# A change to a kernel

A Trainium2 kernel in raw Bass. Each change is traced through the code before it is run; then its result is given, and at the end why.

## The inputs

From the reference program:

~~~python
kernel_name = 'mk_conv_seq_d2_conv_nchw512_6e242d'
~~~

The reference program's inputs, by name, type and shape:

~~~text
x: float32 [2, 512, 48, 48]
L0_conv_gn_w: float32 [512]
L0_conv_gn_b: float32 [512]
L0_conv_qkv_w: float32 [1536, 512]
L0_conv_qkv_b: float32 [1536]
L0_conv_proj_w: float32 [512, 512]
L0_conv_proj_b: float32 [512]
L1_conv_Wq: float32 [576, 512]
L1_conv_Wk: float32 [576, 512]
L1_conv_Wv: float32 [512, 512]
L1_conv_Wout: float32 [512, 512]
L1_conv_bout: float32 [512]
~~~

## The kernel

This version passes the check below. Parts that the changes do not touch are left out, as marked.

~~~python
from contextlib import ExitStack
import concourse.bass as bass
from concourse import mybir
F32 = mybir.dt.float32
F32R = mybir.dt.float32r
ALU = mybir.AluOpType
ACT = mybir.ActivationFunctionType
AX = mybir.AxisListType
P = 128
B, C, HW = 2, 512, 48 * 48
T = B * HW
CT = C // P
D = 64
PAIRS = C // (2 * D)
GROUP = C // 32
CH = 384
NCH = T // CH
TT = CH // P
KT = HW // P
JB = HW // CH
KC = KT // 3
SLOTS = 2 * KC
NB = B * PAIRS * JB
SCALE = float(D) ** -0.5
GN_EPS = 1e-5
SHIFT_DVE = 208
EXP_LAG = 8
PV_LAG = SLOTS + 5
PV_COUNTS = [2, 2, 2, 2, 1, 2, 1, 1, 2, 1, 1, 1]
PV_TILES = [list(range(sum(PV_COUNTS[:v]), sum(PV_COUNTS[:v + 1]))) for v in range(SLOTS)]
DEN_AT = SLOTS - KT // 2
LAST_USE = [max(max(v for v in range(SLOTS) if set(PV_TILES[v]) & {3 * c, 3 * c + 1, 3 * c + 2}),
                DEN_AT + (3 * c + 2) // 2) for c in range(KC)]
INVERT_AT = [0, 1, 2, 4, 5, 6]
PARTS = len(INVERT_AT)
def is_block(t, *numbers):
    return isinstance(t, int) and t in numbers
def sb_(ctx, nc, name, shape, dt=F32):
    return ctx.enter_context(nc.sbuf_tensor(name, shape, dt))
def group_norm_stage(nc, x_sb, par, gmat, x_d):
    with ExitStack() as ctx:
# ... lines 42 to 48 left out
        aa = sb_(ctx, nc, "gn_scale", [P, B * CT])
        bb = sb_(ctx, nc, "gn_shift", [P, B * CT])
        pm = ctx.enter_context(nc.psum_tensor("gn_mean", [P, 512], F32))
        pv = ctx.enter_context(nc.psum_tensor("gn_pvar", [P, 512], F32))
        x_in = [ctx.enter_context(nc.semaphore(f"x_in{n}")) for n in range(B * CT)]
        stats = ctx.enter_context(nc.semaphore("stats"))
        mean_mm = ctx.enter_context(nc.semaphore("mean_mm"))
        var_mm = ctx.enter_context(nc.semaphore("var_mm"))
        dev_done = ctx.enter_context(nc.semaphore("dev_done"))
        var_done = ctx.enter_context(nc.semaphore("var_done"))
        root_done = ctx.enter_context(nc.semaphore("root_done"))
        step = ctx.enter_context(nc.semaphore("gn_step"))
        block = ctx.enter_context(nc.Block())
        N = B * CT
        @block.sync
        def _(sp):
            for n in range(N):
                b, c = divmod(n, CT)
                sp.dma_start(x_sb[:, c, b * HW:(b + 1) * HW],
                             x_d[c * P:(c + 1) * P, b * HW:(b + 1) * HW]).then_inc(x_in[n], 16)
        @block.tensor
        def _(pe):
            pe.wait_ge(stats, N)
            nc.tensor.matmul(pm[:, 0:N], gmat[:, :], mv[:, :, 0], start=True, stop=True).then_inc(mean_mm, 1)
            pe.wait_ge(dev_done, 1)
            nc.tensor.matmul(pv[:, 0:N], gmat[:, :], vv[:, :], start=True, stop=True).then_inc(var_mm, 1)
        @block.scalar
        def _(act):
            act.wait_ge(var_done, 1)
            nc.scalar.activation(sd[:, :], vv[:, :], ACT.Sqrt).then_inc(root_done, 1)
        @block.vector
        def _(dve):
            done = [0]
            def then(ins):
                done[0] += 1
                ins.then_inc(step, 1)
                return done[0]
            for n in range(N):
# ... lines 87 to 110 left out
            k = then(nc.vector.tensor_scalar(tmp[:, :], tmp[:, :], -0.5, 1.5, ALU.mult, ALU.add))
            dve.wait_ge(step, k)
            k = then(nc.vector.tensor_tensor(rs[:, :], rs[:, :], tmp[:, :], ALU.mult))
            dve.wait_ge(step, k)
            for b in range(B):
                s = slice(b * CT, (b + 1) * CT)
                k = then(nc.vector.tensor_tensor(aa[:, s], rs[:, s], par["gn_w"], ALU.mult))
            dve.wait_ge(step, k)
            k = then(nc.vector.tensor_tensor(tmp[:, :], aa[:, :], pm[:, 0:N], ALU.mult))
            dve.wait_ge(step, k)
            for b in range(B):
                s = slice(b * CT, (b + 1) * CT)
                k = then(nc.vector.tensor_tensor(bb[:, s], par["gn_b"], tmp[:, s], ALU.subtract))
            dve.wait_ge(step, k)
            for n in range(N):
                b, c = divmod(n, CT)
                xs = x_sb[:, c, b * HW:(b + 1) * HW]
                nc.vector.tensor_scalar(xs, xs, aa[:, n:n + 1], bb[:, n:n + 1], ALU.mult, ALU.add)
def load_stage(nc, loads):
    with ExitStack() as ctx:
        loaded = ctx.enter_context(nc.semaphore("const_loaded"))
        block = ctx.enter_context(nc.Block())
        @block.sync
        def _(sp):
            for dst, src in loads:
                sp.dma_start(dst, src).then_inc(loaded, 16)
            sp.wait_ge(loaded, 16 * len(loads))
def chunk_stage(nc, name, psum, bufs, src=None, out_proj=None, qkv=None):
    with ExitStack() as ctx:
        def sem(n):
            return ctx.enter_context(nc.semaphore(f"{name}_{n}"))
        xc, att, res, hl, vo = bufs["xc"], bufs["att"], bufs["res"], bufs["hl"], bufs["vo"]
        att_in = [sem(f"att_in{p}") for p in range(2)]
        res_in = [sem(f"res_in{p}") for p in range(2)]
        xc_ready = sem("xc_ready")
        out_mm = sem("out_mm")
        qk_mm = sem("qk_mm")
        v_mm = sem("v_mm")
        high_done = sem("high_done")
        low_done = sem("low_done")
        v_done = sem("v_done")
        q_stored, k_stored = sem("q_stored"), sem("k_stored")
        v_stored = [sem(f"v_stored{p}") for p in range(2)]
        x_stored = [sem(f"x_stored{p}") for p in range(2)]
        block = ctx.enter_context(nc.Block())
        MT = 2 * CT
        XR = CT if out_proj else 1
        def qk_bank(m):
            return psum[:, m % 4, 0:CH]
        def v_bank(p, tt):
            return psum[:, 4 + (TT * p + tt) % 2, 0:C]
        def out_bank(m):
            return psum[:, 6 + m % 2, 0:CH]
        @block.sync
        def _(sp):
            with sp.Fori(0, NCH // 2) as it:
                for p in range(2):
                    i = 2 * it + p
                    tok = bass.ds(i * CH, CH)
                    if out_proj:
                        sp.wait_ge(out_mm, CT * (2 * it))
                        sp.dma_start(att[p][:, :, :], out_proj["att"].rearrange("(c p) t -> p c t", p=P)[:, :, tok])\
                            .then_inc(att_in[p], 16)
                        sp.wait_ge(xc_ready, XR * (2 * it))
                        sp.dma_start(res[p][:, :, :], out_proj["res"].rearrange("(c p) t -> p c t", p=P)[:, :, tok])\
                            .then_inc(res_in[p], 16)
                for p in range(2):
                    i = 2 * it + p
                    tok = bass.ds(i * CH, CH)
                    if out_proj:
                        sp.wait_ge(xc_ready, XR * (i + 1))
                        sp.dma_start(out_proj["dst"].rearrange("(c p) t -> p c t", p=P)[:, :, tok], xc[p][:, :, :])\
                            .then_inc(x_stored[p], 16)
                    if qkv:
                        for half, stored in ((0, q_stored), (1, k_stored)):
                            sp.wait_ge(low_done, MT * i + CT * (half + 1))
                            sp.dma_start(
                                qkv["qk"].rearrange("m w p t -> p (m w) t")[:, half * MT:(half + 1) * MT, tok],
                                hl[half].rearrange("p m w t -> p (m w) t")).then_inc(stored, 16)
                        sp.wait_ge(v_done, TT * (i + 1))
                        sp.dma_start(qkv["v"][bass.ds(i * CH, CH), :].rearrange("(a p) d -> p a d", p=P),
                                     vo[p][:, :, :]).then_inc(v_stored[p], 16)
            for p in range(2):
                if out_proj:
                    sp.wait_ge(x_stored[p], 16 * (NCH // 2))
                if qkv:
                    sp.wait_ge(v_stored[p], 16 * (NCH // 2))
            if qkv:
                sp.wait_ge(q_stored, 16 * NCH)
                sp.wait_ge(k_stored, 16 * NCH)
        @block.tensor
        def _(pe):
            with pe.Fori(0, NCH // 2) as it:
                for p in range(2):
                    i = 2 * it + p
                    if out_proj:
                        pe.wait_ge(att_in[p], 16 * (it + 1))
                        for m in range(CT):
                            if m >= 2:
                                pe.wait_ge(xc_ready, XR * i + m - 1)
                            for c in range(CT):
                                mm = nc.tensor.matmul(out_bank(m), out_proj["w"][:, c, m * P:(m + 1) * P],
                                                      att[p][:, c, :], start=(c == 0), stop=(c == CT - 1))
                            mm.then_inc(out_mm, 1)
                    pe.wait_ge(xc_ready, XR * (i + 1))
                    if not qkv:
                        continue
                    for m in range(MT):
                        if m >= 4:
                            pe.wait_ge(low_done, MT * i + m - 3)
                        elif m == 0:
                            pe.wait_ge(low_done, MT * i)
                        for c in range(CT):
                            mm = nc.tensor.matmul(qk_bank(m), qkv["w"][:, c, m * P:(m + 1) * P], xc[p][:, c, :],
                                                  start=(c == 0), stop=(c == CT - 1 and not qkv["emb"]))
                        if qkv["emb"]:
                            e = qkv["emb"]
                            mm = nc.tensor.matmul(qk_bank(m), e["w"][:, m * P:(m + 1) * P],
                                                  e["x"][:, bass.ds(i * CH, CH)], start=False, stop=True)
                        mm.then_inc(qk_mm, 1)
                    for tt in range(TT):
                        if tt >= 2:
                            pe.wait_ge(v_done, TT * i + tt - 1)
                        elif tt == 0:
                            pe.wait_ge(v_done, TT * i)
                        for c in range(CT):
                            mm = nc.tensor.matmul(v_bank(p, tt), xc[p][:, c, tt * P:(tt + 1) * P], qkv["wv"][:, c, :],
                                                  start=(c == 0), stop=(c == CT - 1))
                        mm.then_inc(v_mm, 1)
        @block.scalar
        def _(act):
            if not qkv:
                return
            with act.Fori(0, NCH // 2) as it:
                for p in range(2):
                    i = 2 * it + p
                    for m in range(MT):
                        half, mm = divmod(m, CT)
                        if mm == 0:
                            act.wait_ge((q_stored, k_stored)[half], 16 * i)
                        act.wait_ge(qk_mm, MT * i + m + 1)
                        high = hl[half][:, mm, 0, :].bitcast(F32R)
                        if qkv["bias"] is not None:
                            a = nc.scalar.activation(high, qk_bank(m), ACT.Identity, bias=qkv["bias"][:, m:m + 1])
                        else:
                            a = nc.scalar.activation(high, qk_bank(m), ACT.Copy)
                        a.then_inc(high_done, 1)
        @block.vector
        def _(dve):
            with dve.Fori(0, NCH // 2) as it:
                for p in range(2):
                    i = 2 * it + p
                    if out_proj:
                        dve.wait_ge(res_in[p], 16 * (it + 1))
                        dve.wait_ge(x_stored[p], 16 * it)
                        if qkv:
                            dve.wait_ge(v_mm, TT * (2 * it))
                        for m in range(CT):
                            dve.wait_ge(out_mm, CT * i + m + 1)
                            nc.vector.scalar_tensor_tensor(
                                out=xc[p][:, m, :], in0=out_bank(m), scalar=out_proj["bias"][:, m:m + 1],
                                in1=res[p][:, m, :], op0=ALU.add, op1=ALU.add).then_inc(xc_ready, 1)
                    else:
                        dve.wait_ge(v_mm, TT * (2 * it))
                        nc.vector.tensor_copy(xc[p][:, :, :], src[:, :, bass.ds(i * CH, CH)]).then_inc(xc_ready, 1)
                    if not qkv:
                        continue
                    for m in range(MT):
                        half, mm = divmod(m, CT)
                        dve.wait_ge(high_done, MT * i + m + 1)
                        high, low = hl[half][:, mm, 0, :], hl[half][:, mm, 1, :].bitcast(F32R)
                        if qkv["bias"] is not None:
                            d = nc.vector.scalar_tensor_tensor(out=low, in0=qk_bank(m), scalar=qkv["bias"][:, m:m + 1],
                                                               in1=high, op0=ALU.add, op1=ALU.subtract)
                        else:
                            d = nc.vector.tensor_tensor(low, qk_bank(m), high, ALU.subtract)
                        d.then_inc(low_done, 1)
                    for tt in range(TT):
                        if tt == 0:
                            dve.wait_ge(v_stored[p], 16 * it)
                        dve.wait_ge(v_mm, TT * i + tt + 1)
                        if qkv["bv"] is not None:
                            d = nc.vector.tensor_tensor(vo[p][:, tt, :], v_bank(p, tt), qkv["bv"][:, :], ALU.add)
                        else:
                            d = nc.vector.tensor_copy(vo[p][:, tt, :], v_bank(p, tt))
                        d.then_inc(v_done, 1)
def attention_stage(nc, name, psum, bufs, qk_d, v_d, att_d):
    with ExitStack() as ctx:
        def sem(n):
            return ctx.enter_context(nc.semaphore(f"{name}_{n}"))
# ... lines 301 to 321 left out
        stored = [sem(f"stored{p}") for p in range(2)]
        block = ctx.enter_context(nc.Block())
        def scored_count(g):
            return SLOTS + g + 1
# ... lines 326 to 489 left out
        def _(pool):
            pool.sem_inc(pool_shifted, SLOTS)
            with pool.Fori(0, NB // 2) as it:
                for par in range(2):
                    t = 2 * it + par
                    for e in range(2):
                        u = 2 * t + e
                        pool.wait_ge(folded, 2 * (u + 1))
                        pool.wait_ge(dve_shifted, shifted_count(KC * (u - 1) - 1))
                        pool.wait_ge(pool_shifted, shifted_count(KC * (u - 1) - 1))
                        pool.sem_inc(reducing, 1)
                        nc.gpsimd.partition_all_reduce(mx[e][:, :], fold[e][:, :], P, bass.bass_isa.ReduceOp.max)\
                            .then_inc(mx_ready, 1)
                        for c in range(KC):
                            pool.wait_ge(mx_ready, u + 1)
                            pool.wait_ge(copied, SLOTS * t + KC * e + c + 1)
                            shift_part(nc.gpsimd, chunk_of(par, KC * e + c), e, SHIFT_DVE, CH)\
                                .then_inc(pool_shifted, 1)
# ... lines 508 to 568 left out
def first_scores(pe, nc, psum, kst, qst, q_in, k_in, s, scored):
# ... lines 570 to 572 left out
    for k in range(3):
        for w in range(2):
            mm = nc.tensor.matmul(psum[:, 3 * s + k, 0:CH], kst[:, 0, (3 * s + k) * P:(3 * s + k + 1) * P],
                                  qst[0][:, 2 * w, :], start=(w == 0), stop=(w == 1))
    mm.then_inc(scored, 1)
def program(nc, x, params, qkv_w, qkv_bv, proj_w, w1, w1v, w1e, wout, emb, consts, out):
    def dram(name, shape, dt=F32):
        return nc.dram_tensor(name, shape, dt, kind="Internal").ap()
    qk_d = dram("qk_scratch", (2 * CT, 2, P, T))
    v_d = dram("v_scratch", (T, C))
    att_d = dram("att_scratch", (C, T))
    h_d = dram("h_scratch", (C, T))
    with ExitStack() as ctx:
        const_sb = sb_(ctx, nc, "const_sb", [P, 32 + P + P])
        par_sb = sb_(ctx, nc, "par_sb", [P, 2 * CT + 2 * CT + CT + CT])
        ones, sel, gmat = const_sb[:, 0:32], const_sb[:, 32:32 + P], const_sb[:, 32 + P:32 + 2 * P]
        load_stage(nc, [(const_sb[:, :], consts), (par_sb[:, :], params)])
        par = {"gn_w": par_sb[:, 0:CT], "gn_b": par_sb[:, CT:2 * CT], "qkv_b": par_sb[:, 2 * CT:4 * CT],
               "proj_b": par_sb[:, 4 * CT:5 * CT], "bout": par_sb[:, 5 * CT:6 * CT]}
        def weights(w):
            return w.rearrange("(c p) n -> p c n", p=P)
        def chunk_bufs(c2, stage, out_proj, qkv):
            def two(name, shape):
                return [sb_(c2, nc, f"{name}{i}_{stage}", shape) for i in range(2)]
            return {"xc": two("xc", [P, CT, CH]),
                    "att": two("attc", [P, CT, CH]) if out_proj else None,
                    "res": two("resc", [P, CT, CH]) if out_proj else None,
                    "hl": two("hl", [P, CT, 2, CH]) if qkv else None,
                    "vo": two("vo", [P, TT, C]) if qkv else None}
        def attention(layer):
            with ExitStack() as c2:
                psum = c2.enter_context(nc.psum_tensor(f"psum_att{layer}", [P, 8, 512], F32))
                def two(name, shape, dt=F32):
                    return [sb_(c2, nc, f"{name}{i}_{layer}", shape, dt) for i in range(2)]
                bufs = {"kst": sb_(c2, nc, f"kst_{layer}", [P, 2, HW], F32R), "qst": two("qst", [P, 4, CH], F32R),
                        "vst": sb_(c2, nc, f"vst_{layer}", [P, KT, P]), "prob": two("prob", [P, 2, KT, CH]),
                        "run": two("run", [P, 3, CH]), "fold": two("fold", [P, CH]), "mx": two("mx", [P, CH]),
                        "den": sb_(c2, nc, f"den_{layer}", [P, CH]), "dsp": sb_(c2, nc, f"dsp_{layer}", [P, CH]), "pvr": sb_(c2, nc, f"pvr_{layer}", [P, CH]),
                        "rec": sb_(c2, nc, f"rec_{layer}", [P, CH]), "ob": two("ob", [P, CH]),
                        "ones": ones, "sel": sel}
                attention_stage(nc, f"att{layer}", psum, bufs, qk_d, v_d, att_d)
        with ExitStack() as c1:
            x_sb = sb_(c1, nc, "x_sb", [P, CT, T])
            wq = sb_(c1, nc, "wq0", [P, CT, 3 * C])
            bv = sb_(c1, nc, "bv0", [P, C])
            load_stage(nc, [(wq[:, :, :], weights(qkv_w)), (bv[:, :], qkv_bv.partition_broadcast(P))])
            group_norm_stage(nc, x_sb, par, gmat, x)
            psum = c1.enter_context(nc.psum_tensor("psum_0", [P, 8, 512], F32))
            chunk_stage(nc, "l0", psum, chunk_bufs(c1, "l0", False, True), src=x_sb,
                        qkv={"w": wq[:, :, 0:2 * C], "wv": wq[:, :, 2 * C:3 * C], "bias": par["qkv_b"], "bv": bv,
                             "emb": None, "qk": qk_d, "v": v_d})
        attention(0)
        with ExitStack() as c1:
# ... lines 626 to 629 left out
            em = sb_(c1, nc, "em1", [P, T])
            load_stage(nc, [(wo[:, :, :], weights(proj_w)), (wq[:, :, :], weights(w1)), (wv[:, :, :], weights(w1v)),
                            (we[:, :], w1e), (em[:, 0:HW], emb), (em[:, HW:T], emb)])
            psum = c1.enter_context(nc.psum_tensor("psum_1", [P, 8, 512], F32))
            chunk_stage(nc, "l1", psum, chunk_bufs(c1, "l1", True, True),
                        out_proj={"w": wo, "bias": par["proj_b"], "att": att_d, "res": x, "dst": h_d},
                        qkv={"w": wq, "wv": wv, "bias": None, "bv": None, "emb": {"w": we, "x": em},
                             "qk": qk_d, "v": v_d})
        attention(1)
        with ExitStack() as c1:
            wo = sb_(c1, nc, "wo1", [P, CT, C])
            load_stage(nc, [(wo[:, :, :], weights(wout))])
            psum = c1.enter_context(nc.psum_tensor("psum_2", [P, 8, 512], F32))
            chunk_stage(nc, "l2", psum, chunk_bufs(c1, "l2", True, False),
                        out_proj={"w": wo, "bias": par["bout"], "att": att_d, "res": h_d, "dst": out})
def position_embedding(np):
    f = np.float32
    n, side = 16, 48
    lx = np.log2(np.maximum(np.arange(side * n), 1).astype(f))
    lx[0] = -2.0
    lx = lx.reshape(side, n).T * np.arange(1, n + 1, dtype=f)[:, None]
    freq = np.stack([np.cos(lx), np.sin(lx)], 1).reshape(2 * n, side, 1)
    xx = np.arange(0, n * side, dtype=f).reshape(side, n).T
    th = (np.arange(n, dtype=f) + f(0.5))[:, None] * xx / f(side * n) * f(6.283185307179586)
    time = np.stack([np.cos(th), np.sin(th)], 1).reshape(2 * n, 1, side)
    e = np.zeros((P, side, side), f)
    e[0:2 * n] = freq
    e[2 * n:4 * n] = time
    return e.reshape(P, side * side)
def constants(np):
    f = np.float32
    sel = np.zeros((P, P), f)
    for e in range(2):
        sel[64 * e, 64 * e:64 * e + 64] = 1
        sel[64 * e + 32, 64 * e:64 * e + 64] = 1
    g = np.kron(np.eye(P // GROUP, dtype=f), np.full((GROUP, GROUP), 1.0 / GROUP, f))
    return np.ascontiguousarray(np.concatenate([np.ones((P, 32), f), sel, g], 1))
def kernel(x, L0_conv_gn_w, L0_conv_gn_b, L0_conv_qkv_w, L0_conv_qkv_b, L0_conv_proj_w, L0_conv_proj_b,
# ... lines 668 to 671 left out
    def cols(v):
        return np.asarray(v).reshape(-1, P).T
    qkv_w = np.asarray(L0_conv_qkv_w).reshape(8, D, 3, C).transpose(3, 2, 0, 1).reshape(C, 3 * C)
    qkv_b = np.asarray(L0_conv_qkv_b).reshape(8, D, 3).transpose(2, 0, 1).reshape(3 * C)
    wqk = np.concatenate([np.asarray(L1_conv_Wq), np.asarray(L1_conv_Wk)], 1)
    we = np.zeros((P, 2 * C), np.float32)
# ... lines 678 to 692 left out
    ins = {k[3:]: nc.dram_tensor(k, v.shape, F32, kind="ExternalInput").ap() for k, v in arrays.items()}
    out = nc.dram_tensor("out_y", (C, T), F32, kind="ExternalOutput").ap()
# ... lines 695 to 699 left out
~~~

## The check

Each version is built for the chip and then run in the instruction-level simulator with its race detector on. The run must end, and the outputs must be finite and agree with the reference within bounds. A version can fail by a data race, a semaphore race, a deadlock, NaN or inf, wrong values, a read of memory that it has not written, or a refusal by the build. The simulator fills memory that was never written with NaN and refuses most reads of bytes that still belong to an earlier tile. The race detector takes semaphore waits and drains, with what follows from them, as order. Queue order serves between TensorE's matmuls and transposes, except in the row-tile case below; on another engine it does not order a compute instruction's write after an earlier compute instruction's read, whatever the distance. It also counts as data races, when nothing orders them, two engines on one PSUM bank and 32-partition quadrant, reads included; two matmuls from different row tiles of one tiling mode into one bank and quadrant; and two Pool instructions in which different Q7 cores both read or both write the same 16 partitions, the cores being counted from each operand's start partition. A wait on an engine's compute instruction covers its earlier compute instructions. Most reads of SBUF or PSUM bytes last written under another tensor's name are refused, padding included.

## Change 1, to the kernel above

~~~diff
--- before.py
+++ after.py
@@ -7,7 +7,8 @@
 ACT = mybir.ActivationFunctionType
 AX = mybir.AxisListType
 P = 128
-B, C, HW = 2, 512, 48 * 48
+SIDE = 48
+B, C, HW = 2, 512, SIDE * SIDE
 T = B * HW
 CT = C // P
 D = 64
@@ -37,7 +38,7 @@
     return isinstance(t, int) and t in numbers
 def sb_(ctx, nc, name, shape, dt=F32):
     return ctx.enter_context(nc.sbuf_tensor(name, shape, dt))
-def group_norm_stage(nc, x_sb, par, gmat, x_d):
+def group_norm_stage(nc, x_sb, aa, bb, par, gmat, x_d, others):
     with ExitStack() as ctx:
         st = sb_(ctx, nc, "gn_stats", [P, B * CT, JB, 6])
         mv = sb_(ctx, nc, "gn_mv", [P, B * CT, 2])
@@ -46,11 +47,10 @@
         sd = sb_(ctx, nc, "gn_sd", [P, B * CT])
         rs = sb_(ctx, nc, "gn_rstd", [P, B * CT])
         tmp = sb_(ctx, nc, "gn_tmp", [P, B * CT])
-        aa = sb_(ctx, nc, "gn_scale", [P, B * CT])
-        bb = sb_(ctx, nc, "gn_shift", [P, B * CT])
         pm = ctx.enter_context(nc.psum_tensor("gn_mean", [P, 512], F32))
         pv = ctx.enter_context(nc.psum_tensor("gn_pvar", [P, 512], F32))
         x_in = [ctx.enter_context(nc.semaphore(f"x_in{n}")) for n in range(B * CT)]
+        others_in = ctx.enter_context(nc.semaphore("others_in"))
         stats = ctx.enter_context(nc.semaphore("stats"))
         mean_mm = ctx.enter_context(nc.semaphore("mean_mm"))
         var_mm = ctx.enter_context(nc.semaphore("var_mm"))
@@ -66,8 +66,12 @@
                 b, c = divmod(n, CT)
                 sp.dma_start(x_sb[:, c, b * HW:(b + 1) * HW],
                              x_d[c * P:(c + 1) * P, b * HW:(b + 1) * HW]).then_inc(x_in[n], 16)
+                if n == 0:
+                    for dst, src in others:
+                        sp.dma_start(dst, src).then_inc(others_in, 16)
         @block.tensor
         def _(pe):
+            pe.wait_ge(others_in, 16 * len(others))
             pe.wait_ge(stats, N)
             nc.tensor.matmul(pm[:, 0:N], gmat[:, :], mv[:, :, 0], start=True, stop=True).then_inc(mean_mm, 1)
             pe.wait_ge(dev_done, 1)
@@ -121,179 +125,305 @@
             for b in range(B):
                 s = slice(b * CT, (b + 1) * CT)
                 k = then(nc.vector.tensor_tensor(bb[:, s], par["gn_b"], tmp[:, s], ALU.subtract))
-            dve.wait_ge(step, k)
-            for n in range(N):
-                b, c = divmod(n, CT)
-                xs = x_sb[:, c, b * HW:(b + 1) * HW]
-                nc.vector.tensor_scalar(xs, xs, aa[:, n:n + 1], bb[:, n:n + 1], ALU.mult, ALU.add)
-def load_stage(nc, loads):
-    with ExitStack() as ctx:
-        loaded = ctx.enter_context(nc.semaphore("const_loaded"))
-        block = ctx.enter_context(nc.Block())
-        @block.sync
-        def _(sp):
-            for dst, src in loads:
-                sp.dma_start(dst, src).then_inc(loaded, 16)
-            sp.wait_ge(loaded, 16 * len(loads))
-def chunk_stage(nc, name, psum, bufs, src=None, out_proj=None, qkv=None):
+def out_projection(nc, bank, w, att):
+    for c in range(CT):
+        mm = nc.tensor.matmul(bank, w[c], att[:, c, :], start=(c == 0), stop=(c == CT - 1))
+    return mm
+def qkv_stage(nc, name, psum, bufs, weights, qkv, norm=None, out_proj=None):
     with ExitStack() as ctx:
         def sem(n):
             return ctx.enter_context(nc.semaphore(f"{name}_{n}"))
         xc, att, res, hl, vo = bufs["xc"], bufs["att"], bufs["res"], bufs["hl"], bufs["vo"]
+        emb, bias, bv = qkv["emb"], qkv["bias"], qkv["bv"]
+        w_in = [sem(f"w_in{n}") for n in range(len(weights))]
         att_in = [sem(f"att_in{p}") for p in range(2)]
         res_in = [sem(f"res_in{p}") for p in range(2)]
         xc_ready = sem("xc_ready")
         out_mm = sem("out_mm")
         qk_mm = sem("qk_mm")
         v_mm = sem("v_mm")
+        summed = sem("summed")
         high_done = sem("high_done")
         low_done = sem("low_done")
         v_done = sem("v_done")
         q_stored, k_stored = sem("q_stored"), sem("k_stored")
         v_stored = [sem(f"v_stored{p}") for p in range(2)]
         x_stored = [sem(f"x_stored{p}") for p in range(2)]
+        emb_mm, emb_copied = sem("emb_mm"), sem("emb_copied")
+        emb_dve, emb_pool = sem("emb_dve"), sem("emb_pool")
         block = ctx.enter_context(nc.Block())
         MT = 2 * CT
-        XR = CT if out_proj else 1
         def qk_bank(m):
             return psum[:, m % 4, 0:CH]
         def v_bank(p, tt):
             return psum[:, 4 + (TT * p + tt) % 2, 0:C]
         def out_bank(m):
             return psum[:, 6 + m % 2, 0:CH]
+        def tokens(i):
+            return bass.ds(i * CH, CH)
+        def pairs_of_chunks(engine, pair):
+            pair(0, False)
+            with engine.Fori(1, NCH // 2 - 1) as it:
+                pair(it, False)
+            pair(NCH // 2 - 1, True)
+        def add_embedding(engine, m):
+            rows = bufs["emb_parts"][:, m, 0:SIDE].unsqueeze(2).broadcast_to([P, SIDE, SIDE])
+            cols = bufs["emb_parts"][:, m, SIDE:2 * SIDE].unsqueeze(1).broadcast_to([P, SIDE, SIDE])
+            return engine.tensor_tensor(bufs["emb_table"][:, m, :].rearrange("p (h w) -> p h w", h=SIDE),
+                                        rows, cols, ALU.add)
         @block.sync
         def _(sp):
-            with sp.Fori(0, NCH // 2) as it:
+            def load_att(i, p):
+                sp.dma_start(att[p][:, :, :], out_proj["att"].rearrange("(c p) t -> p c t", p=P)[:, :, tokens(i)])\
+                    .then_inc(att_in[p], 16)
+            def load_res(i, p):
+                sp.dma_start(res[p][:, :, :], out_proj["res"].rearrange("(c p) t -> p c t", p=P)[:, :, tokens(i)])\
+                    .then_inc(res_in[p], 16)
+            for n, (dst, src) in enumerate(weights):
+                if out_proj and n == out_proj["loads_at"]:
+                    load_att(0, 0)
+                    load_res(0, 0)
+                sp.dma_start(dst, src).then_inc(w_in[n], 16)
+            if out_proj:
+                load_att(1, 1)
+                load_res(1, 1)
+            def pair(it, last):
                 for p in range(2):
                     i = 2 * it + p
-                    tok = bass.ds(i * CH, CH)
                     if out_proj:
-                        sp.wait_ge(out_mm, CT * (2 * it))
-                        sp.dma_start(att[p][:, :, :], out_proj["att"].rearrange("(c p) t -> p c t", p=P)[:, :, tok])\
-                            .then_inc(att_in[p], 16)
-                        sp.wait_ge(xc_ready, XR * (2 * it))
-                        sp.dma_start(res[p][:, :, :], out_proj["res"].rearrange("(c p) t -> p c t", p=P)[:, :, tok])\
-                            .then_inc(res_in[p], 16)
-                for p in range(2):
-                    i = 2 * it + p
-                    tok = bass.ds(i * CH, CH)
-                    if out_proj:
-                        sp.wait_ge(xc_ready, XR * (i + 1))
-                        sp.dma_start(out_proj["dst"].rearrange("(c p) t -> p c t", p=P)[:, :, tok], xc[p][:, :, :])\
-                            .then_inc(x_stored[p], 16)
-                    if qkv:
-                        for half, stored in ((0, q_stored), (1, k_stored)):
-                            sp.wait_ge(low_done, MT * i + CT * (half + 1))
-                            sp.dma_start(
-                                qkv["qk"].rearrange("m w p t -> p (m w) t")[:, half * MT:(half + 1) * MT, tok],
-                                hl[half].rearrange("p m w t -> p (m w) t")).then_inc(stored, 16)
-                        sp.wait_ge(v_done, TT * (i + 1))
-                        sp.dma_start(qkv["v"][bass.ds(i * CH, CH), :].rearrange("(a p) d -> p a d", p=P),
-                                     vo[p][:, :, :]).then_inc(v_stored[p], 16)
+                        if not last:
+                            sp.wait_ge(out_mm, CT * (i + 1))
+                            load_att(i + 2, p)
+                        sp.wait_ge(xc_ready, CT * (i + 1))
+                        if not last:
+                            load_res(i + 2, p)
+                        sp.dma_start(out_proj["dst"].rearrange("(c p) t -> p c t", p=P)[:, :, tokens(i)],
+                                     xc[p][:, :, :]).then_inc(x_stored[p], 16)
+                    for half, stored in ((0, q_stored), (1, k_stored)):
+                        sp.wait_ge(low_done, MT * i + CT * (half + 1))
+                        sp.dma_start(qkv["qk"].rearrange("m w p t -> p (m w) t")[:, half * MT:(half + 1) * MT, tokens(i)],
+                                     hl[half].rearrange("p m w t -> p (m w) t")).then_inc(stored, 16)
+                    sp.wait_ge(v_done, TT * (i + 1))
+                    sp.dma_start(qkv["v"][tokens(i), :].rearrange("(a p) d -> p a d", p=P),
+                                 vo[p][:, :, :]).then_inc(v_stored[p], 16)
+            pairs_of_chunks(sp, pair)
             for p in range(2):
                 if out_proj:
                     sp.wait_ge(x_stored[p], 16 * (NCH // 2))
-                if qkv:
-                    sp.wait_ge(v_stored[p], 16 * (NCH // 2))
-            if qkv:
-                sp.wait_ge(q_stored, 16 * NCH)
-                sp.wait_ge(k_stored, 16 * NCH)
+                sp.wait_ge(v_stored[p], 16 * (NCH // 2))
+            sp.wait_ge(q_stored, 16 * NCH)
+            sp.wait_ge(k_stored, 16 * NCH)
         @block.tensor
         def _(pe):
-            with pe.Fori(0, NCH // 2) as it:
+            def out_tiles(i, p):
+                pe.wait_ge(att_in[p], 16 * (i // 2 + 1))
+                for m in range(CT):
+                    if m >= 2:
+                        pe.wait_ge(xc_ready, CT * i + m - 1)
+                    elif m == 0 and not is_block(i, 0):
+                        pe.wait_ge(xc_ready, CT * i)
+                    w = [out_proj["w"][:, c, m * P:(m + 1) * P] for c in range(CT)]
+                    out_projection(nc, out_bank(m), w, att[p]).then_inc(out_mm, 1)
+            if emb:
+                pe.wait_ge(w_in[emb["w_at"]], 16)
+                pe.wait_ge(w_in[emb["x_at"]], 16)
+                for m in range(MT):
+                    mm = nc.tensor.matmul(psum[:, 4 + m // 4, (m % 4) * P:(m % 4) * P + 2 * SIDE],
+                                          emb["w"][:, m * P:(m + 1) * P], emb["x"][:, :], start=True, stop=True)
+                mm.then_inc(emb_mm, 1)
+            if out_proj:
+                pe.wait_ge(w_in[out_proj["w_at"]], 16)
+                out_tiles(0, 0)
+            pe.wait_ge(w_in[qkv["w_at"]], 16)
+            def pair(it, last):
                 for p in range(2):
                     i = 2 * it + p
-                    if out_proj:
-                        pe.wait_ge(att_in[p], 16 * (it + 1))
-                        for m in range(CT):
-                            if m >= 2:
-                                pe.wait_ge(xc_ready, XR * i + m - 1)
-                            for c in range(CT):
-                                mm = nc.tensor.matmul(out_bank(m), out_proj["w"][:, c, m * P:(m + 1) * P],
-                                                      att[p][:, c, :], start=(c == 0), stop=(c == CT - 1))
-                            mm.then_inc(out_mm, 1)
-                    pe.wait_ge(xc_ready, XR * (i + 1))
-                    if not qkv:
-                        continue
+                    pe.wait_ge(xc_ready, CT * (i + 1))
                     for m in range(MT):
                         if m >= 4:
                             pe.wait_ge(low_done, MT * i + m - 3)
-                        elif m == 0:
+                        elif m == 0 and not is_block(i, 0):
                             pe.wait_ge(low_done, MT * i)
                         for c in range(CT):
                             mm = nc.tensor.matmul(qk_bank(m), qkv["w"][:, c, m * P:(m + 1) * P], xc[p][:, c, :],
-                                                  start=(c == 0), stop=(c == CT - 1 and not qkv["emb"]))
-                        if qkv["emb"]:
-                            e = qkv["emb"]
-                            mm = nc.tensor.matmul(qk_bank(m), e["w"][:, m * P:(m + 1) * P],
-                                                  e["x"][:, bass.ds(i * CH, CH)], start=False, stop=True)
+                                                  start=(c == 0), stop=(c == CT - 1))
                         mm.then_inc(qk_mm, 1)
+                    if out_proj and not (last and p == 1):
+                        out_tiles(i + 1, 1 - p)
+                    if is_block(i, 0):
+                        pe.wait_ge(w_in[qkv["wv_at"]], 16)
+                        if emb:
+                            pe.wait_ge(emb_copied, 1)
                     for tt in range(TT):
                         if tt >= 2:
                             pe.wait_ge(v_done, TT * i + tt - 1)
-                        elif tt == 0:
+                        elif tt == 0 and not is_block(i, 0):
                             pe.wait_ge(v_done, TT * i)
                         for c in range(CT):
                             mm = nc.tensor.matmul(v_bank(p, tt), xc[p][:, c, tt * P:(tt + 1) * P], qkv["wv"][:, c, :],
                                                   start=(c == 0), stop=(c == CT - 1))
                         mm.then_inc(v_mm, 1)
+            pairs_of_chunks(pe, pair)
         @block.scalar
         def _(act):
-            if not qkv:
-                return
-            with act.Fori(0, NCH // 2) as it:
+            if emb:
+                act.wait_ge(emb_mm, 1)
+                nc.scalar.activation(bufs["emb_parts"][:, :, :].rearrange("p (a m) t -> p a m t", a=2),
+                                     psum[:, 4:6, :].rearrange("p a (m t) -> p a m t", m=4)[:, :, :, 0:2 * SIDE],
+                                     ACT.Copy).then_inc(emb_copied, 1)
+            def pair(it, last):
                 for p in range(2):
                     i = 2 * it + p
                     for m in range(MT):
-                        half, mm = divmod(m, CT)
-                        if mm == 0:
+                        half, mt = divmod(m, CT)
+                        if mt == 0 and not is_block(i, 0):
                             act.wait_ge((q_stored, k_stored)[half], 16 * i)
-                        act.wait_ge(qk_mm, MT * i + m + 1)
-                        high = hl[half][:, mm, 0, :].bitcast(F32R)
-                        if qkv["bias"] is not None:
-                            a = nc.scalar.activation(high, qk_bank(m), ACT.Identity, bias=qkv["bias"][:, m:m + 1])
+                        high = hl[half][:, mt, 0, :].bitcast(F32R)
+                        if emb:
+                            act.wait_ge(summed, MT * i + m + 1)
+                            a = nc.scalar.activation(high, bufs["sum"][m % 2][:, :], ACT.Copy)
                         else:
-                            a = nc.scalar.activation(high, qk_bank(m), ACT.Copy)
+                            act.wait_ge(qk_mm, MT * i + m + 1)
+                            a = nc.scalar.activation(high, qk_bank(m), ACT.Identity, bias=bias[:, m:m + 1])
                         a.then_inc(high_done, 1)
+            pairs_of_chunks(act, pair)
+        @block.gpsimd
+        def _(pool):
+            if emb:
+                pool.wait_ge(emb_copied, 1)
+                for m in range(1, MT, 2):
+                    add_embedding(nc.gpsimd, m).then_inc(emb_pool, 1)
         @block.vector
         def _(dve):
-            with dve.Fori(0, NCH // 2) as it:
+            def input_chunk(i, p):
+                if out_proj:
+                    dve.wait_ge(res_in[p], 16 * (i // 2 + 1))
+                if not is_block(i, 0, 1):
+                    if out_proj:
+                        dve.wait_ge(x_stored[p], 16 * (i // 2))
+                    dve.wait_ge(v_mm, TT * (i - 1))
+                for c in range(CT):
+                    if out_proj:
+                        dve.wait_ge(out_mm, CT * i + c + 1)
+                        d = nc.vector.scalar_tensor_tensor(out=xc[p][:, c, :], in0=out_bank(c),
+                                                           scalar=out_proj["bias"][:, c:c + 1], in1=res[p][:, c, :],
+                                                           op0=ALU.add, op1=ALU.add)
+                    else:
+                        n = bass.ds(i // JB * CT + c, 1)
+                        d = nc.vector.tensor_scalar(xc[p][:, c, :], norm["x"][:, c, tokens(i)], norm["scale"][:, n],
+                                                    norm["shift"][:, n], ALU.mult, ALU.add)
+                    d.then_inc(xc_ready, 1)
+            if emb:
+                dve.wait_ge(emb_copied, 1)
+                for m in range(0, MT, 2):
+                    if m == 2:
+                        input_chunk(0, 0)
+                    add_embedding(nc.vector, m).then_inc(emb_dve, 1)
+            else:
+                input_chunk(0, 0)
+            def pair(it, last):
                 for p in range(2):
                     i = 2 * it + p
-                    if out_proj:
-                        dve.wait_ge(res_in[p], 16 * (it + 1))
-                        dve.wait_ge(x_stored[p], 16 * it)
-                        if qkv:
-                            dve.wait_ge(v_mm, TT * (2 * it))
-                        for m in range(CT):
-                            dve.wait_ge(out_mm, CT * i + m + 1)
-                            nc.vector.scalar_tensor_tensor(
-                                out=xc[p][:, m, :], in0=out_bank(m), scalar=out_proj["bias"][:, m:m + 1],
-                                in1=res[p][:, m, :], op0=ALU.add, op1=ALU.add).then_inc(xc_ready, 1)
-                    else:
-                        dve.wait_ge(v_mm, TT * (2 * it))
-                        nc.vector.tensor_copy(xc[p][:, :, :], src[:, :, bass.ds(i * CH, CH)]).then_inc(xc_ready, 1)
-                    if not qkv:
-                        continue
                     for m in range(MT):
-                        half, mm = divmod(m, CT)
-                        dve.wait_ge(high_done, MT * i + m + 1)
-                        high, low = hl[half][:, mm, 0, :], hl[half][:, mm, 1, :].bitcast(F32R)
-                        if qkv["bias"] is not None:
-                            d = nc.vector.scalar_tensor_tensor(out=low, in0=qk_bank(m), scalar=qkv["bias"][:, m:m + 1],
-                                                               in1=high, op0=ALU.add, op1=ALU.subtract)
+                        half, mt = divmod(m, CT)
+                        high, low = hl[half][:, mt, 0, :], hl[half][:, mt, 1, :].bitcast(F32R)
+                        if emb:
+                            if is_block(i, 0):
+                                dve.wait_ge((emb_dve, emb_pool)[m % 2], m // 2 + 1)
+                            dve.wait_ge(qk_mm, MT * i + m + 1)
+                            if not (is_block(i, 0) and m < 2):
+                                dve.wait_ge(low_done, MT * i + m - 1)
+                            nc.vector.tensor_tensor(bufs["sum"][m % 2][:, :], qk_bank(m),
+                                                    emb_of(i, m), ALU.add).then_inc(summed, 1)
+                            dve.wait_ge(high_done, MT * i + m + 1)
+                            nc.vector.tensor_tensor(low, bufs["sum"][m % 2][:, :], high, ALU.subtract)\
+                                .then_inc(low_done, 1)
                         else:
-                            d = nc.vector.tensor_tensor(low, qk_bank(m), high, ALU.subtract)
-                        d.then_inc(low_done, 1)
+                            dve.wait_ge(high_done, MT * i + m + 1)
+                            nc.vector.scalar_tensor_tensor(out=low, in0=qk_bank(m), scalar=bias[:, m:m + 1], in1=high,
+                                                           op0=ALU.add, op1=ALU.subtract).then_inc(low_done, 1)
+                    if not (last and p == 1):
+                        input_chunk(i + 1, 1 - p)
                     for tt in range(TT):
-                        if tt == 0:
+                        if tt == 0 and not is_block(i, 0, 1):
                             dve.wait_ge(v_stored[p], 16 * it)
                         dve.wait_ge(v_mm, TT * i + tt + 1)
-                        if qkv["bv"] is not None:
-                            d = nc.vector.tensor_tensor(vo[p][:, tt, :], v_bank(p, tt), qkv["bv"][:, :], ALU.add)
+                        if bv is not None:
+                            d = nc.vector.tensor_tensor(vo[p][:, tt, :], v_bank(p, tt), bv[:, :], ALU.add)
                         else:
                             d = nc.vector.tensor_copy(vo[p][:, tt, :], v_bank(p, tt))
                         d.then_inc(v_done, 1)
+            def emb_of(i, m):
+                return bufs["emb_table"][:, m, bass.ds(i % JB * CH, CH)]
+            pairs_of_chunks(dve, pair)
+def output_stage(nc, name, psum, bufs, w, weights, bias, att_d, res_d, out_d):
+    with ExitStack() as ctx:
+        def sem(n):
+            return ctx.enter_context(nc.semaphore(f"{name}_{n}"))
+        xc, att, res = bufs["xc"], bufs["att"], bufs["res"]
+        w_in = sem("w_in")
+        att_in = [sem(f"att_in{p}") for p in range(2)]
+        res_in = [sem(f"res_in{p}") for p in range(2)]
+        out_mm, summed = sem("out_mm"), sem("summed")
+        stored = [sem(f"stored{p}") for p in range(2)]
+        block = ctx.enter_context(nc.Block())
+        def rows(d, i):
+            return d.rearrange("(c p) t -> p c t", p=P)[:, :, bass.ds(i * CH, CH)]
+        def bank(p, m):
+            return psum[:, CT * p + m, 0:CH]
+        @block.sync
+        def _(sp):
+            sp.dma_start(att[0][:, :, :], rows(att_d, 0)).then_inc(att_in[0], 16)
+            sp.dma_start(w[:, :, :], weights).then_inc(w_in, 16)
+            sp.dma_start(res[0][:, :, :], rows(res_d, 0)).then_inc(res_in[0], 16)
+            sp.dma_start(att[1][:, :, :], rows(att_d, 1)).then_inc(att_in[1], 16)
+            sp.dma_start(res[1][:, :, :], rows(res_d, 1)).then_inc(res_in[1], 16)
+            with sp.Fori(0, NCH // 2 - 1) as it:
+                for p in range(2):
+                    i = 2 * it + p
+                    sp.wait_ge(out_mm, CT * (i + 1))
+                    sp.dma_start(att[p][:, :, :], rows(att_d, i + 2)).then_inc(att_in[p], 16)
+                    sp.wait_ge(summed, CT * (i + 1))
+                    sp.dma_start(res[p][:, :, :], rows(res_d, i + 2)).then_inc(res_in[p], 16)
+        @block.scalar
+        def _(act):
+            with act.Fori(0, NCH // 2) as it:
+                for p in range(2):
+                    act.wait_ge(summed, CT * (2 * it + p + 1))
+                    act.dma_start(rows(out_d, 2 * it + p), xc[p][:, :, :]).then_inc(stored[p], 16)
+            for p in range(2):
+                act.wait_ge(stored[p], 16 * (NCH // 2))
+        @block.tensor
+        def _(pe):
+            pe.wait_ge(w_in, 16)
+            def pair(it):
+                for p in range(2):
+                    i = 2 * it + p
+                    pe.wait_ge(att_in[p], 16 * (it + 1))
+                    if not is_block(i, 0, 1):
+                        pe.wait_ge(summed, CT * (i - 1))
+                    for m in range(CT):
+                        out_projection(nc, bank(p, m), [w[:, c, m * P:(m + 1) * P] for c in range(CT)], att[p])\
+                            .then_inc(out_mm, 1)
+            pair(0)
+            with pe.Fori(1, NCH // 2) as it:
+                pair(it)
+        @block.vector
+        def _(dve):
+            def pair(it):
+                for p in range(2):
+                    i = 2 * it + p
+                    dve.wait_ge(res_in[p], 16 * (it + 1))
+                    if not is_block(i, 0, 1):
+                        dve.wait_ge(stored[p], 16 * it)
+                    for m in range(CT):
+                        dve.wait_ge(out_mm, CT * i + m + 1)
+                        nc.vector.scalar_tensor_tensor(out=xc[p][:, m, :], in0=bank(p, m), scalar=bias[:, m:m + 1],
+                                                       in1=res[p][:, m, :], op0=ALU.add, op1=ALU.add)\
+                            .then_inc(summed, 1)
+            pair(0)
+            with dve.Fori(1, NCH // 2) as it:
+                pair(it)
 def attention_stage(nc, name, psum, bufs, qk_d, v_d, att_d):
     with ExitStack() as ctx:
         def sem(n):
@@ -586,7 +716,6 @@
         const_sb = sb_(ctx, nc, "const_sb", [P, 32 + P + P])
         par_sb = sb_(ctx, nc, "par_sb", [P, 2 * CT + 2 * CT + CT + CT])
         ones, sel, gmat = const_sb[:, 0:32], const_sb[:, 32:32 + P], const_sb[:, 32 + P:32 + 2 * P]
-        load_stage(nc, [(const_sb[:, :], consts), (par_sb[:, :], params)])
         par = {"gn_w": par_sb[:, 0:CT], "gn_b": par_sb[:, CT:2 * CT], "qkv_b": par_sb[:, 2 * CT:4 * CT],
                "proj_b": par_sb[:, 4 * CT:5 * CT], "bout": par_sb[:, 5 * CT:6 * CT]}
         def weights(w):
@@ -613,49 +742,57 @@
                 attention_stage(nc, f"att{layer}", psum, bufs, qk_d, v_d, att_d)
         with ExitStack() as c1:
             x_sb = sb_(c1, nc, "x_sb", [P, CT, T])
+            scale, shift = sb_(c1, nc, "gn_scale", [P, B * CT]), sb_(c1, nc, "gn_shift", [P, B * CT])
             wq = sb_(c1, nc, "wq0", [P, CT, 3 * C])
             bv = sb_(c1, nc, "bv0", [P, C])
-            load_stage(nc, [(wq[:, :, :], weights(qkv_w)), (bv[:, :], qkv_bv.partition_broadcast(P))])
-            group_norm_stage(nc, x_sb, par, gmat, x)
+            group_norm_stage(nc, x_sb, scale, shift, par, gmat, x, [(const_sb[:, :], consts), (par_sb[:, :], params)])
             psum = c1.enter_context(nc.psum_tensor("psum_0", [P, 8, 512], F32))
-            chunk_stage(nc, "l0", psum, chunk_bufs(c1, "l0", False, True), src=x_sb,
-                        qkv={"w": wq[:, :, 0:2 * C], "wv": wq[:, :, 2 * C:3 * C], "bias": par["qkv_b"], "bv": bv,
-                             "emb": None, "qk": qk_d, "v": v_d})
+            w = weights(qkv_w)
+            qkv_stage(nc, "l0", psum, chunk_bufs(c1, "l0", False, True),
+                      [(wq[:, :, 0:2 * C], w[:, :, 0:2 * C]), (wq[:, :, 2 * C:3 * C], w[:, :, 2 * C:3 * C]),
+                       (bv[:, :], qkv_bv.partition_broadcast(P))],
+                      {"w": wq[:, :, 0:2 * C], "w_at": 0, "wv": wq[:, :, 2 * C:3 * C], "wv_at": 1,
+                       "bias": par["qkv_b"], "bv": bv, "emb": None, "qk": qk_d, "v": v_d},
+                      norm={"x": x_sb, "scale": scale, "shift": shift})
         attention(0)
         with ExitStack() as c1:
             wo = sb_(c1, nc, "wo0", [P, CT, C])
             wq = sb_(c1, nc, "wq1", [P, CT, 2 * C])
             wv = sb_(c1, nc, "wv1", [P, CT, C])
             we = sb_(c1, nc, "we1", [P, 2 * C])
-            em = sb_(c1, nc, "em1", [P, T])
-            load_stage(nc, [(wo[:, :, :], weights(proj_w)), (wq[:, :, :], weights(w1)), (wv[:, :, :], weights(w1v)),
-                            (we[:, :], w1e), (em[:, 0:HW], emb), (em[:, HW:T], emb)])
+            em = sb_(c1, nc, "em1", [P, 2 * SIDE])
+            bufs = chunk_bufs(c1, "l1", True, True)
+            bufs["emb_parts"] = sb_(c1, nc, "emb_parts", [P, 2 * CT, 2 * SIDE])
+            bufs["emb_table"] = sb_(c1, nc, "emb_table", [P, 2 * CT, HW])
+            bufs["sum"] = [sb_(c1, nc, f"qk_sum{n}", [P, CH]) for n in range(2)]
             psum = c1.enter_context(nc.psum_tensor("psum_1", [P, 8, 512], F32))
-            chunk_stage(nc, "l1", psum, chunk_bufs(c1, "l1", True, True),
-                        out_proj={"w": wo, "bias": par["proj_b"], "att": att_d, "res": x, "dst": h_d},
-                        qkv={"w": wq, "wv": wv, "bias": None, "bv": None, "emb": {"w": we, "x": em},
-                             "qk": qk_d, "v": v_d})
+            qkv_stage(nc, "l1", psum, bufs,
+                      [(we[:, :], w1e), (em[:, :], emb), (wo[:, :, :], weights(proj_w)),
+                       (wq[:, :, :], weights(w1)), (wv[:, :, :], weights(w1v))],
+                      {"w": wq, "w_at": 3, "wv": wv, "wv_at": 4, "bias": None, "bv": None,
+                       "emb": {"w": we, "w_at": 0, "x": em, "x_at": 1}, "qk": qk_d, "v": v_d},
+                      out_proj={"w": wo, "w_at": 2, "loads_at": 3, "bias": par["proj_b"], "att": att_d, "res": x,
+                                "dst": h_d})
         attention(1)
         with ExitStack() as c1:
             wo = sb_(c1, nc, "wo1", [P, CT, C])
-            load_stage(nc, [(wo[:, :, :], weights(wout))])
             psum = c1.enter_context(nc.psum_tensor("psum_2", [P, 8, 512], F32))
-            chunk_stage(nc, "l2", psum, chunk_bufs(c1, "l2", True, False),
-                        out_proj={"w": wo, "bias": par["bout"], "att": att_d, "res": h_d, "dst": out})
+            output_stage(nc, "l2", psum, chunk_bufs(c1, "l2", True, False), wo, weights(wout), par["bout"], att_d,
+                         h_d, out)
 def position_embedding(np):
     f = np.float32
-    n, side = 16, 48
+    n, side = 16, SIDE
     lx = np.log2(np.maximum(np.arange(side * n), 1).astype(f))
     lx[0] = -2.0
     lx = lx.reshape(side, n).T * np.arange(1, n + 1, dtype=f)[:, None]
-    freq = np.stack([np.cos(lx), np.sin(lx)], 1).reshape(2 * n, side, 1)
+    freq = np.stack([np.cos(lx), np.sin(lx)], 1).reshape(2 * n, side)
     xx = np.arange(0, n * side, dtype=f).reshape(side, n).T
     th = (np.arange(n, dtype=f) + f(0.5))[:, None] * xx / f(side * n) * f(6.283185307179586)
-    time = np.stack([np.cos(th), np.sin(th)], 1).reshape(2 * n, 1, side)
-    e = np.zeros((P, side, side), f)
-    e[0:2 * n] = freq
-    e[2 * n:4 * n] = time
-    return e.reshape(P, side * side)
+    time = np.stack([np.cos(th), np.sin(th)], 1).reshape(2 * n, side)
+    e = np.zeros((P, 2 * side), f)
+    e[0:2 * n, 0:side] = freq
+    e[2 * n:4 * n, side:] = time
+    return e
 def constants(np):
     f = np.float32
     sel = np.zeros((P, P), f)
~~~

### Trace

1. The diff in order.
 - Constants: `SIDE` replaces the literal 48.
 - `group_norm_stage`: `aa`/`bb` are passed in, `others` loads go on a new semaphore `others_in`, PE waits on it, and the final in-place normalise is removed.
 - `load_stage` is removed, with its wait `16 * len(loads)`.
 - `chunk_stage` becomes `qkv_stage`: semaphores `w_in[n]`, `summed`, `emb_*`; weight loads inside the block; peeled first and last pairs; `out_tiles` one chunk ahead; embedding parts computed in banks 4 and 5; `sum` buffers; a Pool block.
 - `output_stage` is new: banks `CT * p + m`, stores from ACT.
 - `program`: `l0` loads wq (two halves) and `bv`; `l1` adds `emb_parts`, `emb_table`, `sum`; `em` shrinks to 96 columns.
 - `position_embedding` returns rows and columns instead of the full table.

2. `others` in group norm. const_sb and par_sb are loaded after `n == 0`, with two increments of 16. PE does `pe.wait_ge(others_in, 16 * len(others))`, which is 32, the full total, so no partial count can pass. gmat is read by PE after that wait. par["gn_w"] and par["gn_b"] are read by DVE in the `aa` and `bb` lines, and DVE has no `others_in` wait of its own. The lines where DVE waits on the PE results are left out. However, the printed line `tmp = aa * pm` needs pm, and the `rs` chain goes through `sd`, which ACT makes after `var_done`, so the statistics go through PE's matmuls, which follow the wait. The ordering is transitive as far as the printed lines show.

3. Removed normalise. x_sb stays raw, and `input_chunk` computes `x*scale+shift` into xc with index `i // JB * CT + c`. NCH = 4608/384 = 12 and JB = 6: i = 0 gives 0..3, i = 5 gives 0..3, i = 6 and i = 11 give 4..7. aa and bb are laid out as b*CT+c, so the values match. They are written in the previous block, and the stage's end separates them.

4. Weights in `qkv_stage`, `l0`. The list is [(wq 0:1024), (wq 1024:1536), (bv)], with `w_in[0]`, `w_in[1]`, `w_in[2]`. Who waits on each? PE: `pe.wait_ge(w_in[qkv["w_at"]], 16)` with w_at 0, and `pe.wait_ge(w_in[qkv["wv_at"]], 16)` with wv_at 1. The emb and out_proj waits are skipped, since both are None. ACT, DVE and SP contain no `w_in` wait. Nothing waits on `w_in[2]`, in any engine.

5. Does another chain order the bv load before its reader? The reader is DVE in chunk 0: `nc.vector.tensor_tensor(vo[p][:, tt, :], v_bank(p, tt), bv[:, :], ALU.add)`. Before it for i = 0, tt = 0, DVE waits `high_done` up to 8 and `v_mm` 1; the `v_stored` wait is skipped for blocks 0 and 1. v_mm follows PE's waits on `w_in[0]` and `w_in[1]`. The bv DMA is issued third on SP, after both. The Trainium skill's DMA page says that DMAs are not ordered with each other by sharing an engine or queue, and that the ordering an author has is the completion semaphore. Completion of `w_in[1]` therefore says nothing about bv. SP's later stores wait on low_done, q_stored and so on, never on `w_in[2]`. In the old code `load_stage` waited for bv (`16 * len(loads)`), and that wait left with the block. The DMA write of `bv` and DVE's read are unordered: a data race on every schedule, even where the bytes happen to arrive in time.

6. `l1` weights: we 0, em 1, wo 2, wq 3, wv 4. PE waits w_at 0, x_at 1, 2, 3, and 4 before the first v matmul. All five are covered. bv is None there, so `tensor_copy` is used.

7. Embedding in `l1`. PE writes banks 4 and 5, columns (m%4)*128 to +96, eight single start/stop matmuls. Each start clears only bits, and nothing accumulates, so the packing is sound. ACT waits `emb_mm` 1, which is on the last matmul, and copies both banks. PE's v matmuls into those banks wait `emb_copied`. Pool writes odd m, DVE even m, both after `emb_copied`; both read SBUF only. DVE waits `emb_dve`/`emb_pool` at `m // 2 + 1` in block 0: m = 7 gives emb_pool 4, of four. Values: freq varies along h (`unsqueeze(2)`), time along w, as before.

8. `sum` buffers. DVE writes sum[m%2] after `low_done >= MT*i+m-1`: at i = 0, m = 2 that is 1, so low 0 is done, and ACT's read of sum 0 preceded high_done 1. At i = 1, m = 0 it is 7, so m = 6 is done. PE reuses bank m%4 after low_done m-3, which is past DVE's read.

9. Lookahead. `input_chunk(i+1)` writes xc[1-p] after `v_mm >= TT*i` (argument i+1), so chunk i-1's matmuls are done: i+1 = 2 gives 3. `x_stored[0] >= 16` covers its store. PE's `out_tiles(i+1)` is issued before v of chunk i, and DVE's `input_chunk(i+1)` before the v copies, in the same order, so no cycle forms. At i = 11 both are skipped. SP loads i+2 only when not last, ending at 11.

10. `output_stage`. Bank reuse waits `summed >= CT*(i-1)`: i = 2 gives 4, chunk 0 summed. xc reuse waits `stored[p] >= 16*it`. Loads of i+2 wait out_mm and summed of chunk i. The last loads, 10 and 11, come from it = 4. Final stores are awaited by ACT.

11. Space in `l1`: weights 36864, em 384, xc/att/res 36864, hl 24576, vo 12288, emb_parts 3072, emb_table 73728, sum 3072, constants 1248, together 192096 bytes against about 212992. There is room.

12. Weighing. Layer 0 is reached first, and its bv read in chunk 0 lacks any order with the load. No earlier refusal or deadlock was found in the printed lines. SP issues the bv load third, with no wait before it in its block, so a read of unwritten bytes is less likely to be what shows. The forecast is a data race on `bv0` between SP's DMA and VectorE.

Verdict before the run: it fails with a data race (chance of passing: 4 in 100).

### Result

The version failed with a data race.

~~~text
RaceCondition: Single-core race (core 0)
READ(bv0) without proper synchronization with prior op WRITE(bv0) that updates l0_w_in2 to 16, but this READ only waited on l0_w_in2 >= 0. The prior op is SDMA packets on HWDGE queue of SP (qSPDynamicHW) engines 0,1,2,3,4,5,6,7,8,9,10,11,12,13,14,15 (#12 on engine 0).
Prior Instruction I-188 :  SP DMACopy out=[dt.float32@bv0_set:[[512, 128], [1, 512]]] in=[dt.float32@in_qkv_bv_set:[[0, 128], [1, 512]]] queue=qSPDynamicHW mode=Copy oob_is_err=True cce_op=AluOpType.bypass single_packet=False ant_dge_precooked=True  update:S[l0_w_in2]+=16
Current Instruction I-829 : DVE TensorTensor wait:S[l0_v_mm]>=1 out=[dt.float32@vo0_l0_set:[[1536, 128], [1, 512]]] in=[dt.float32@psum_0_set+2048:[[4096, 128], [1, 512]], dt.float32@bv0_set:[[512, 128], [1, 512]]] op=AluOpType.add  update:S[l0_v_done]++1
~~~

## Trying a fix

Step 5 found this fault: I-829 is VectorE's read of `bv0`, I-188 the load that raises `l0_w_in2` to 16, and the read "only waited on l0_w_in2 >= 0". VectorE must wait for 16 before its first `bv` addition; later chunks then follow.

~~~diff
--- before.py
+++ after.py
@@ -350,4 +350,6 @@
                         dve.wait_ge(v_mm, TT * i + tt + 1)
                         if bv is not None:
+                            if tt == 0 and is_block(i, 0):
+                                dve.wait_ge(w_in[qkv["bv_at"]], 16)
                             d = nc.vector.tensor_tensor(vo[p][:, tt, :], v_bank(p, tt), bv[:, :], ALU.add)
                         else:
@@ -753,5 +755,5 @@
                        (bv[:, :], qkv_bv.partition_broadcast(P))],
                       {"w": wq[:, :, 0:2 * C], "w_at": 0, "wv": wq[:, :, 2 * C:3 * C], "wv_at": 1,
-                       "bias": par["qkv_b"], "bv": bv, "emb": None, "qk": qk_d, "v": v_d},
+                       "bias": par["qkv_b"], "bv": bv, "bv_at": 2, "emb": None, "qk": qk_d, "v": v_d},
                       norm={"x": x_sb, "scale": scale, "shift": shift})
         attention(0)
~~~

The wait takes the full 16 of the only DMA on `l0_w_in2`, so the whole `bv0` write precedes the first addition. SP issues that load before any wait in its block, so no cycle arises. Layer 1 has `bv` None and never looks up `bv_at`. The main risk is a fault in layer 1 or `output_stage` that the early stop hid; their counts, banks and buffer reuse hold in the printed lines. Chance of passing: 88 in 100.

The patched version passed the check.

The run confirms that this fault is cured and that no other one shows in the check; the patched version was not run on a chip. The patch gives up only VectorE's freedom to start its first value-bias addition before `bv` lands. One wording is too strong: "VectorE must wait". A wait on `w_in[2]` by PE before its first v matmul would also serve, carried over by `v_mm`.

## Why change 1 failed

The deciding rule is in the Trainium skill's DMA page: a DMA's data is known to have landed when its own full completion count has arrived, and an earlier DMA on the same queue or engine is no substitute. The finished `wv` load therefore says nothing about `bv`, which SP issues after it. In the kernel before the change, `sp.wait_ge(loaded, 16 * len(loads))` covered it.

A chip has the same missing order and could add stale bytes whenever the load lands late (not run).

The trace in hindsight. The forecast before the change was run was right, for the right cause. Steps 4 and 5 decided it.

Step 1's "two halves" is false: the `wq` parts are 1024 and 512 columns, as step 4 has them. Step 5 wrongly lists `q_stored` among the waits before SP's stores: in `l0` those stores wait on `low_done` and `v_done`, and SP waits on `q_stored` only after the last pair; its conclusion about `w_in[2]` stands. The 192096 bytes of step 11 recount correctly.

Step 2 rested partly on left-out lines of `group_norm_stage`. The patched version keeps that code and passed, which settles it for the checker, along with the embedding tables, the lookahead and `output_stage`.

To carry over. When a load stage that waited for all its loads is split into one semaphore per load, list every loaded buffer and find a wait for the full count of its own semaphore on a path to the first read on each engine that reads it, small bias operands included.
